# A change to a kernel

A Trainium2 kernel in raw Bass. Each change is traced through the code before it is run; then its result is given, and at the end why.

## The inputs

From the reference program:

~~~python
kernel_name = 'mk_adaln_d2_jaxref_r8_3e0628'
~~~

The reference program's inputs, by name, type and shape:

~~~text
L0_attn_x: float32 [8, 512, 128]
L0_attn_w: float32 [128]
L0_attn_u: float32 [128]
L0_attn_time_mix_k: float32 [1, 1, 128]
L0_attn_time_mix_v: float32 [1, 1, 128]
L0_attn_time_mix_r: float32 [1, 1, 128]
L0_attn_Wk: float32 [128, 128]
L0_attn_Wv: float32 [128, 128]
L0_attn_Wr: float32 [128, 128]
L0_attn_Wo: float32 [128, 128]
L0_ffn_weight: float32 [128, 128]
L0_ffn_bias: float32 [128]
L0_c: float32 [8, 128]
L0_wmod: float32 [128, 768]
L1_attn_w_cq: float32 [128, 96]
L1_attn_g_qnorm: float32 [96]
L1_attn_w_dq_nope: float32 [96, 512]
L1_attn_w_dq_rope: float32 [96, 1024]
L1_attn_w_ckv: float32 [128, 32]
L1_attn_g_kvnorm: float32 [32]
L1_attn_w_dk_nope: float32 [32, 512]
L1_attn_w_dv: float32 [32, 512]
L1_attn_w_krope: float32 [128, 64]
L1_attn_w_imp: float32 [128, 1]
L1_attn_w_selk: float32 [128, 1536]
L1_attn_w_selv: float32 [128, 512]
L1_attn_w_wink: float32 [128, 1536]
L1_attn_w_winv: float32 [128, 512]
L1_attn_w_gate: float32 [128, 3]
L1_attn_w_proj: float32 [512, 128]
L1_ffn_wf: float32 [128, 128]
L1_ffn_uf: float32 [128, 128]
L1_ffn_bf: float32 [128]
L1_ffn_wi: float32 [128, 128]
L1_ffn_ui: float32 [128, 128]
L1_ffn_bi: float32 [128]
L1_ffn_wc: float32 [128, 128]
L1_ffn_uc: float32 [128, 128]
L1_ffn_bc: float32 [128]
L1_ffn_wo: float32 [128, 128]
L1_ffn_uo: float32 [128, 128]
L1_ffn_bo: float32 [128]
L1_ffn_in_c: float32 [128]
L1_c: float32 [8, 128]
L1_wmod: float32 [128, 768]
~~~

## The kernel

This version passes the check below. Parts that the changes do not touch are left out, as marked.

~~~python
from contextlib import ExitStack
import concourse.bass as bass
import numpy as np
from concourse import mybir
ALU = mybir.AluOpType
ACT = mybir.ActivationFunctionType
F32 = mybir.dt.float32
BF16 = mybir.dt.bfloat16
FP16 = mybir.dt.float16
FP8 = mybir.dt.float8e4
AX_X = mybir.AxisListType.X
ds = bass.ds
P = 128
B, T = 8, 512
NT = T // P
HALF_B = B // 2
HEADS, NOPE, ROPE, VH = 16, 32, 64, 32
HALF = ROPE // 2
QD = NOPE + ROPE
HG = P // NOPE
# ... lines 21 to 26 stand in the diff
FP6_TO_FP8 = 1.0 / 64
WIDE = [("c", 2 * B), ("vecs", 11), ("gap", 31), ("ident", P), ("wkT", P), ("wvT", P), ("wrT", P), ("woT", P), ("ffn", P),
        ("cqkv", QL + KVL), ("kr", ROPE), ("krsw", ROPE), ("gate", 3), ("imp", 1),
        ("selk", 3 * NG * P), ("selv", HEADS * VH), ("wink", 3 * NG * P), ("winv", HEADS * VH), ("proj", NG * P),
        ("wfT", P), ("ufT", P), ("wiT", P), ("uiT", P), ("wcT", P), ("ucT", P), ("wo2T", P), ("uoT", P),
        ("cos", T), ("sin", T), ("mask", T), ("iota", KEEP)]
# ... lines 33 to 38 left out
DQ_N = 3 * NG * P
KV_N = 2 * HEADS * VH
LAT_N = DQ_N + 1
# ... lines 42 to 55 stand in the diff
RU = GU // GR
T_LAG, D_LAG = 2, 2
PV_TALL, PV_LOW = 10, 14
# ... lines 59 to 79 stand in the diff
        out += [(at, name, q + 1) for at, name in zip(proj, PROJ)]
    out += [(at, name, 0) for at, name in extra]
    return sorted((q * GU + at, name, k) for at, name, k in out)
SLOTS = {(3, "mid"): "cqkv", (3, "end"): "kr", (4, "end"): "nqT",
         (5, "mid"): "x1q", (5, "out"): "x2q", (5, "end"): "nq",
         (6, "mid"): "vw", (6, "out"): "x1k", (6, "end"): "rank",
         (7, "top"): "sel", (7, "next"): "ks", (7, "out"): "x2k", (7, "end"): "nk3",
         (8, "top"): "nk1", (8, "mid"): "vl", (8, "out"): "gates"}
START = [(n, name, 0) for n, name in enumerate(SLOTS.values())]
FIRST = group_tasks(0, 0, first=True)
# ... lines 90 to 95 left out
class Turn:
    def __init__(self, tasks, i=0):
        self.tasks, self.i = tasks, i
        self.index = {(name, k): n for n, (_, name, k) in enumerate(tasks)}
        before = [] if tasks is START else START if tasks is FIRST else START + FIRST
        loops = tasks is FULL or tasks is LAST
        self.filled0 = len(before) + loops * i * len(FULL)
# ... lines 103 to 105 left out
        self.units = units(self.groups)
        self.p0 = i * NG + 1 if loops else 0
        self.u0 = i * (NG * GU) + GU if loops else 0
# ... lines 109 to 111 left out
        self.nb = i + 1 if loops else 0
        self.first, self.last = tasks is FIRST, tasks is LAST
# ... lines 114 to 116 left out
    def filled(self, name, k=0):
        return self.filled0 + (self.index[name, k] + 1)
    def read(self, name, k=0):
        n = self.index[name, k]
        who = READER.get(name, "act")
        return (self.act0 if who == "act" else self.dve0) + readers(self.tasks[:n + 1], who)
    def at(self, step, who=None):
# ... lines 124 to 127 left out
    def g(self, k):
        return (self.g0 + k) % NG
# ... lines 130 to 132 left out
        at = self.c0 + r % (NG * GR) * (NT * HG)
        return slice(at, at + NT * HG)
    def score_bank(self, s):
        return (s if self.first else s + GU) % 3
    def rows(self, s, at):
        r, late = divmod(s - at, RU)
# ... lines 139 to 147 left out
class Steps:
    def __init__(self, eng, sem):
        self.eng, self.sem, self.base, self.n, self.total = eng, sem, 0, 0, 0
    def loop(self, i, per_turn):
        self.base, self.n, self.per = self.total + i * per_turn, 0, per_turn
    def end_loop(self, turns):
        assert self.n == self.per, f"{self.sem}: {self.n} steps in a turn, not {self.per}"
# ... lines 155 to 163 left out
    def settle(self, n=None):
        self.eng.wait_ge(self.sem, self.base + (self.n if n is None else n))
def build(nc, wide_d, mods_d, lat_d, x_d, out_d):
    with ExitStack() as ctx:
        def sb(name, shape, dt=F32):
            return ctx.enter_context(nc.sbuf_tensor(name, shape, dt))
        def sem(name):
            return ctx.enter_context(nc.semaphore(name))
        bank = [ctx.enter_context(nc.psum_tensor(f"bank{n}", [P, 512], F32)) for n in range(8)]
        W = sb("W", [P, WIDE_N])
        def w(name, lo=0, n=None):
            at, size = WIDE_AT[name]
            return W[:, at + lo:at + lo + (size - lo if n is None else n)]
# ... lines 177 to 179 left out
        X = sb("X", [P, B * T])
# ... lines 181 to 185 left out
        gates = sb("gates", [P, B, 3])
# ... lines 187 to 210 left out
        cv = Carve()
        hTc = cv(T)
        latT = cv(T)
# ... lines 214 to 221 stand in the diff
        gi = cv(T)
        c_st = cv(T)
        own = cv.at
# ... lines 225 to 230 left out
        hA = cv(T + 16)[:, 0:T + 2]
        pp = cv(T + 16)[:, 0:T + 2]
        aa = cv(T + 16)[:, 0:T + 2]
# ... lines 234 to 240 stand in the diff
        z = cv(NT, P)
        ev = cv(T)
        num = cv(T)
# ... lines 244 to 253 left out
        xd = cv(NT, P)
        xdT = cv(T)
        q8 = cv(P).bitcast(FP8)
# ... lines 257 to 263 stand in the diff
        Pb = cv(4, T)
        PT = [cv(HG, 7 * P), cv(HG, 3 * P)]
        p2 = cv(T)
        p2T = w("wkT", 0, 4 * P)
# ... lines 268 to 280 left out
        cv = Carve()
        cv.at = own
# ... lines 283 to 378 left out
        s_kr = sem("shared_key_rotated")
        s_rope = sem("rotated_ready")
        s_ksd = sem("selected_keys_ready")
        s_krA = sem("shared_key_moved_even")
        s_krB = sem("shared_key_moved_odd")
        s_ksm = sem("selected_keys_moved")
        s_lq = sem("rotated_queries_moved")
        s_lx = sem("rotated_keys_moved")
        s_ln = sem("q_and_latent_parts_moved")
# ... lines 388 to 390 left out
        s_max = sem("row_max_ready")
        s_p = sem("probs_ready")
# ... lines 393 to 400 left out
        s_nrm = sem("row_normed")
        s_comb = sem("group_combined")
# ... lines 403 to 413 stand in the diff
        s_tga = sem("last_gates_read")
        s_op = sem("out_in_psum")
# ... lines 416 to 420 left out
        def turned(turn, k):
            _, h, _, tiles = turn.units[k]
# ... lines 423 to 425 left out
        def turned_bank(turn, k):
            tiles = turn.units[k][3]
# ... lines 428 to 431 left out
        def _(sp):
            c_at = WIDE_AT["ident"][0] + P
            sp.dma_start(W[:, 0:c_at], wide_d[:, 0:c_at]).then_inc(s_mods, 16)
            sp.dma_start(wmod, mods_d.rearrange("p (l n) -> p l n", l=2)).then_inc(s_mods, 16)
            mid = WIDE_AT["cqkv"][0]
            sp.dma_start(W[:, c_at:mid], wide_d[:, c_at:mid]).then_inc(s_wide, 16)
            xv = x_d.rearrange("b (j p) c -> p b j c", p=P)
            for b in range(B):
                sp.dma_start(X[:, b * T:(b + 1) * T].rearrange("p (j c) -> p j c", c=P), xv[:, b]).then_inc(s_x if b else s_x0, 16)
            sp.dma_start(W[:, mid:], wide_d[:, mid:]).then_inc(s_late, 16)
            sp.dma_start(LW[:], lat_d).then_inc(s_late, 16)
            def lay(stage, dst, part, moved):
                for j in range(HG):
                    sp.dma_start(dst[part * NOPE:(part + 1) * NOPE, j, :],
                                 stage[j * NOPE:(j + 1) * NOPE, :]).then_inc(moved, 16)
            def lay_queries(turn, k):
                par, p = turn.g(k) % 2, turn.p0 + k
                sp.wait_ge(s_rope, p * 2 + 1)
                lay(stX1, Qb[par], 1, s_lq)
                lay(stX2, Qb[par], 2, s_lq)
# ... lines 452 to 458 stand in the diff
            def lay_keys(turn, k):
                par, p = turn.g(k) % 2, turn.p0 + k
                sp.wait_ge(s_rope, p * 2 + 2)
                lay(stX1, Kb[1][par], 1, s_lx)
                lay(stX2, Kb[1][par], 2, s_lx)
                sp.wait_ge(s_ga, turn.read("nk3", k))
# ... lines 465 to 471 stand in the diff
                    lay_shared_odd(shared)
                lay_latent_queries(turn, k)
                lay_keys(turn, k)
                lay_latent_keys(turn, k)
            def lay_selected():
                for part in range(3):
                    for j in range(HG):
                        sp.dma_start(KS[part * NOPE:(part + 1) * NOPE, :, j, :],
                                     ksp[j * NOPE:(j + 1) * NOPE, part]).then_inc(s_ksm, 16)
# ... lines 481 to 487 stand in the diff
            lay_latent_queries(start, 0)
            sp.wait_ge(s_ksd, 1)
            lay_selected()
# ... lines 491 to 504 stand in the diff
            lay_group(turn, 2)
            o_v = out_d.rearrange("b (j p) c -> p b j c", p=P)
            for b in range(B):
                sp.wait_ge(s_ob, b + 1)
                sp.dma_start(o_v[:, b], ob[:, b]).then_inc(s_st, 16)
            sp.wait_ge(s_st, 16 * B)
        @block.gpsimd
        def _(pool):
# ... lines 513 to 525 left out
            def deviation(b, n, seen, moments, used, made):
# ... lines 527 to 534 left out
                pool.tensor_tensor(moves[:, n], nmean, devs[:, n], ALU.mult).then_inc(made, 1)
                pool.wait_ge(made, b + 1)
# ... lines 537 to 552 left out
            def modulate_ffn(b):
                pool.wait_ge(s_n2, b + 1)
                step(pool.tensor_tensor(h2, h2, modrow[:, b % 2:b % 2 + 1, 2].to_broadcast([P, NT, P]), ALU.mult))
                step.settle()
# ... lines 557 to 564 stand in the diff
                if kind == "k":
                    pool.wait_ge(s_lq, p * (16 * 2 * HG) + 16 * 2 * HG)
                elif turn.tasks is not START:
# ... lines 568 to 587 stand in the diff
                step(pool.tensor_tensor(rr, ss, epsc[:, 1:3], ALU.add))
                step.settle()
                pool.tensor_tensor(rr, rr, mhalf.rearrange("p (a j) -> p a j", a=2), ALU.pow).then_inc(s_rr, 1)
            def gate_proj(b):
                for g in range(NG):
                    gate_row = garow1[:, ds(b, 1)].rearrange("p a c -> p (a c)")
                    made = pool.tensor_tensor(projg[:, g], w("proj", g * P, P), gate_row, ALU.mult)
                made.then_inc(s_projg, 1)
            ones_hv = one[:].rearrange("p (h v) -> p h v", h=1).to_broadcast([P, NT * HG, VH])
            def repeat(turn, r):
# ... lines 598 to 601 left out
                elif not turn.first:
                    pool.wait_ge(s_comb, turn.p0 + q)
                row = inv[:, r % 2].rearrange("p (n o) -> p n o", o=1).to_broadcast([P, NT * HG, VH])
                pool.tensor_tensor(ivX.rearrange("p (n v) -> p n v", v=VH), row, ones_hv, ALU.mult).then_inc(s_ix, 1)
# ... lines 606 to 645 left out
            rope(turn, "q", 1)
            rope(turn, "k", 1)
# ... lines 648 to 654 stand in the diff
                rope(turn, "k", 1)
                repeat(turn, 0)
# ... lines 657 to 660 left out
                pool.wait_ge(s_g, turn.filled("vw", 2))
# ... lines 662 to 673 left out
                pool.wait_ge(s_g, turn.filled("op", NG - 2))
# ... lines 675 to 688 left out
        def _(act):
            A = act.activation
            act.wait_ge(s_mods, 32)
            A(silt, w("c"), ACT.Tanh, scale=0.5).then_inc(s_tc, 1)
            act.wait_ge(s_wide, 16)
            A(nwn, vec("w"), ACT.Exp).then_inc(s_ew, 1)
            def row_read(b):
# ... lines 696 to 698 left out
                A(modrow[:, b % 2].rearrange("p a c -> p (a c)"), bank[4][:], ACT.Copy).then_inc(s_rowsa, 1)
            def output_gates(n):
                act.wait_ge(s_gt, n + 1)
                A(garow1[:, n * HALF_B:(n + 1) * HALF_B].rearrange("p b c -> p (b c)"), bank[7][:], ACT.Copy).then_inc(s_gproj, 1)
# ... lines 703 to 713 left out
            def mix_input(b):
# ... lines 715 to 717 left out
                A(hA[:, 1:T + 1], bank[0][:], ACT.Identity, bias=modc[:, 0, b:b + 1], scale=modc[:, 1, b:b + 1]).then_inc(s_h, 1)
            def receptance(b):
# ... lines 720 to 722 left out
                A(tr, bank[3][:], ACT.Tanh, scale=0.5).then_inc(s_tr, 1)
            def exponentials(b):
# ... lines 725 to 730 left out
                A(ex[:, 3], qd, ACT.Relu, bias=nwn).then_inc(s_arg, 1)
                act.wait_ge(s_arg, b + 1)
                A(ex[:, 0:2], ex[:, 0:2], ACT.Exp, scale=-1.0)
                A(ex[:, 2:4], ex[:, 2:4], ACT.Exp, scale=-1.0).then_inc(s_exp, 1)
# ... lines 735 to 739 left out
            def ffn_input(b):
# ... lines 741 to 743 left out
                A(xdT, bank[0][:], ACT.Copy).then_inc(s_xdTr, 1)
# ... lines 745 to 756 left out
            def read(turn, name, k):
                act.wait_ge(s_g, turn.filled(name, k))
                G, p, g = bank[7], turn.p0 + k, turn.g(k)
# ... lines 760 to 772 stand in the diff
                elif name == "nk3":
                    positive(s_lk, p * (16 * HG))
                    last = A(stM, G[:], ACT.Copy)
                elif name in ("vw", "vl"):
                    positive(s_pv, (p - 1) * (2 * GR))
                    last = A(V[int(name == "vw")][g % 2].rearrange("p t c -> p (t c)"), G[:], ACT.Copy)
                elif name == "sel":
                    last = A(sel4, G[:, 0:KEEP], ACT.Identity,
                             bias=modc[:, 6, ds(turn.nb, 1)], scale=modc[:, 7, ds(turn.nb, 1)])
                elif name == "cqkv":
                    if not turn.tasks is START:
                        act.wait_ge(s_c, turn.nb)
# ... lines 785 to 791 left out
                elif name == "z3T":
                    last = A(HT[:, (B - 1) * T:], G[:], ACT.Identity, bias=modc[:, 6, B - 1:B],
                             scale=modc[:, 7, B - 1:B], accum_out=hsum[:, B - 1:B])
                    last.then_inc(s_ga, 1)
                    act.wait_ge(s_ga, turn.read("z3T"))
                    act.sem_inc(s_h3, 1)
                    return
                elif name == "vs":
# ... lines 800 to 822 stand in the diff
                        read(turn, *task)
                    if turn.first and s == 5:
                        normed_attention(B - 1)
                    if turn.first and s in (2, 16):
                        half = s // 16
                        mine = gates[:, half * HALF_B:(half + 1) * HALF_B]
                        act.wait_ge(s_gs, half + 1)
                        A(mine, mine, ACT.Exp, scale=1.0 / T).then_inc(s_ge, 1)
                    k = s - T_LAG
                    if turn.n0 <= k < n_units and MOVER[turn.units[k][3][0]] == "act":
                        act.wait_ge(s_pT, u0 + (k + 1))
                        positive(s_pv, turn.half_free(k))
# ... lines 835 to 854 stand in the diff
                            at_p += n
                        done.then_inc(s_p, 1)
                    r, late, known = turn.rows(s, MOVE)
                    if known and late == 0:
# ... lines 859 to 869 stand in the diff
                if name and READER.get(name, "act") == "act":
                    read(start, name, 0)
            act.wait_ge(s_setup, 1)
            row_read(0)
            for b in range(-2, B + 1):
# ... lines 875 to 891 left out
                if 0 <= b + 1 < B:
                    exponentials(b + 1)
# ... lines 894 to 902 stand in the diff
            for name in TAIL:
                if READER.get(name, "act") == "act":
                    read(turn, name, 0)
            for n, (gate, bias, scale) in enumerate(((gf, hbf, 0.5), (gi, hbi, 0.5), (gg, vec("bc"), 1.0))):
                act.wait_ge(s_tg, n + 1)
                A(gate, bank[n][:], ACT.Tanh, bias=bias, scale=scale).then_inc(s_tga, 1)
            for b in range(B):
# ... lines 910 to 912 left out
                A(ho[:, b % 4], bank[out_bank[b]][:], ACT.Tanh, bias=vec("bo")).then_inc(s_ho, 1)
        @block.vector
        def _(v):
            step = Steps(v, s_dve)
            TS, TT, STT, CP = v.tensor_scalar, v.tensor_tensor, v.scalar_tensor_tensor, v.tensor_copy
# ... lines 918 to 936 left out
            def quantise(b, src):
                nb = NT * P // MXB
# ... lines 939 to 951 left out
                TT(codes, blocks, mxi_(nb, 1).to_broadcast([P, nb, MXB]), ALU.mult, saturate=False).then_inc(s_codes, 1)
            def quantise_weight():
                wT, nb = w("ffn"), P // MXB
# ... lines 955 to 1032 left out
            def maxima(b):
# ... lines 1034 to 1038 left out
                TT(qd, bank[1][:], pp[:, 0:T], ALU.subtract).then_inc(s_qd, 1)
            def wkv(b):
# ... lines 1041 to 1062 left out
                STT(rw, tr, 1.0, num, ALU.add, ALU.mult).then_inc(s_rw, 1)
# ... lines 1064 to 1105 left out
            def tokens(b, j):
                return TS(zc[:, j], X[:, ds(b * T + j * P, P)], stat1[:, ds(b * NT + j, 1), 0],
                          stat1[:, ds(b * NT + j, 1), 1], ALU.subtract, ALU.mult)
            def pick(b, j):
                return TS(onehot[:, j], w("iota"), rankT[:, j, ds(b, 1)], None, ALU.is_equal)
            def read(turn, name, k):
                v.wait_ge(s_g, turn.filled(name, k))
                G = bank[7]
                if name == "o2":
# ... lines 1115 to 1120 stand in the diff
                    v.wait_ge(s_gd, turn.read("score"))
                elif name == "gates":
                    mine = gates[:, turn.first * HALF_B:(turn.first + 1) * HALF_B]
                    CP(mine, G[:, 0:3 * HALF_B].rearrange("p (n b) -> p b n", b=HALF_B)).then_inc(s_gd, 1)
                    v.wait_ge(s_gd, turn.read("gates"))
                    step(v.tensor_reduce(gmx, mine, AX_X, ALU.max))
                    step.settle()
                    TT(mine, mine, gmx.rearrange("p (b o) -> p b o", o=1).to_broadcast([P, HALF_B, 3]), ALU.subtract).then_inc(s_gs, 1)
                elif name == "rank":
                    half = turn.first * HALF_B
                    ranks = G[:].rearrange("p (j b r) -> p j b r", j=NT, r=NOPE)[:, :, :, 0]
                    CP(rankT[:, :, half:half + HALF_B], ranks).then_inc(s_gd, 1)
                    v.wait_ge(s_gd, turn.read("rank"))
                elif name == "op":
                    TT(X[:, ds(turn.b * T, T)], X[:, ds(turn.b * T, T)], G[:], ALU.add).then_inc(s_gd, 1)
                else:
                    kp = G[:, 0:3 * NG * KEEP].rearrange("p (a g k) -> p a g k", a=3, g=NG)
                    cosk = w("cos", 0, KEEP).rearrange("p (o k) -> p o k", o=1).to_broadcast([P, NG, KEEP])
                    sink = w("sin", 0, KEEP).rearrange("p (o k) -> p o k", o=1).to_broadcast([P, NG, KEEP])
                    step(TT(ksp[:, 1], kp[:, 1], cosk, ALU.mult))
                    step(TT(kst, kp[:, 2], sink, ALU.mult))
                    step.settle()
                    step(TT(ksp[:, 1], ksp[:, 1], kst, ALU.subtract))
                    step.settle()
                    step(TT(ksp[:, 2], kp[:, 1], sink, ALU.mult))
                    step(TT(kst, kp[:, 2], cosk, ALU.mult))
                    CP(ksp[:, 0], kp[:, 0]).then_inc(s_gd, 1)
                    step.settle()
                    TT(ksp[:, 2], ksp[:, 2], kst, ALU.add).then_inc(s_ksd, 1)
            def normed_out(b):
                v.wait_ge(s_rstd, b + 1)
                v.wait_ge(s_ksm, (b + 1 if isinstance(b, int) else b + 2) * (16 * 3 * HG))
                for j in range(NT):
                    made = TS(z4[:, j], X[:, ds(b * T + j * P, P)], mv[:, j, 0:1], rstd[:, j:j + 1], ALU.subtract, ALU.mult)
                made.then_inc(s_z4, 1)
# ... lines 1156 to 1163 left out
            def cell_new(before):
                step.settle(before)
                TS(c_st, gf, 0.5, None, ALU.mult).then_inc(s_c, 1)
            def attend(turn):
                n_units, u0, r0, p0 = len(turn.units), turn.u0, turn.r0, turn.p0
                mark = {}
                def gate_of(q, a):
# ... lines 1171 to 1177 stand in the diff
                def selected_sums(q):
                    v.wait_ge(s_p2, p0 + (q + 1))
                    mark["l2"] = step(v.tensor_reduce(l2, p2v, AX_X, ALU.add))
                def selected_inverse():
                    step.settle(mark["l2"])
                    mark["l2"] = step(v.reciprocal(l2, l2))
                def selected_normed(q):
# ... lines 1185 to 1190 stand in the diff
                    if not (turn.first and r < 2):
                        v.wait_ge(s_ix, r0 + (r - 1))
                    step(v.reciprocal(inv[:, r % 2], lsum[:, turn.row_cols(r)]))
                    step.settle()
                    TS(inv[:, r % 2], inv[:, r % 2], gate_of(q, 2 * a), None, ALU.mult).then_inc(s_inv, 1)
                def row_normed(r):
# ... lines 1197 to 1199 left out
                    if a == 0 and not turn.first:
                        v.wait_ge(s_g, turn.filled("op", q - 1))
                    TT(wcT if a else ocT, bank[5][:], ivT, ALU.mult).then_inc(s_nrm, 1)
                def row_added(r):
                    q, a = divmod(r, GR)
                    if a == 1:
                        v.wait_ge(s_nrm, r0 + (r + 1))
                        TT(ocT, ocT, wcT, ALU.add).then_inc(s_comb, 1)
                        v.wait_ge(s_comb, p0 + (q + 1))
                for s in range(turn.n1):
                    task = turn.at(s - 1, "dve")
                    if task:
                        read(turn, *task)
                    if s < n_units:
                        _, _, a, tiles = turn.units[s]
                        v.wait_ge(s_qk, u0 + (s + 1))
                        if not (turn.first and s < 4):
# ... lines 1217 to 1226 stand in the diff
                    k = s - D_LAG
                    if turn.n0 <= k < n_units and MOVER[turn.units[k][3][0]] == "dve":
                        v.wait_ge(s_pT, u0 + (k + 1))
# ... lines 1230 to 1233 left out
                    for at, row_part in ((INVERT, row_inverted), (NORM, row_normed), (ADD, row_added)):
                        r, late, known = turn.rows(s, at)
# ... lines 1236 to 1239 left out
                    if turn.first:
# ... lines 1241 to 1250 left out
                            gates_normed(1)
                            top_counted()
                        if s == 19:
# ... lines 1254 to 1267 stand in the diff
                        if at == 13:
                            v.wait_ge(s_c, turn.nb)
                        tokens(turn.nb, at - 13)
                    if g == 2 and at == 17:
                        for j in range(NT):
                            last = pick(turn.nb, j)
# ... lines 1274 to 1276 left out
                    if g == 0 and not turn.first:
                        if at == 0:
                            step(CP(gtc[:, 1], gates[:, ds(turn.nb, 1)].rearrange("p b n -> p (b n)")))
                        if at == 9:
                            v.wait_ge(s_gd, turn.read("op", q - 1))
# ... lines 1282 to 1337 left out
            def gates_normed(half):
# ... lines 1339 to 1345 left out
                if half == 0:
                    step.settle()
                    step(CP(gtc[:, 1], gates[:, 0]))
            attend(Turn(FIRST))
# ... lines 1350 to 1356 stand in the diff
            step.end_loop(B - 1)
            step(CP(gtc[:, 0], gates[:, B - 1]))
            turn = Turn(LAST, B - 1)
            attend(turn)
            read(turn, "op", NG - 2)
            v.wait_ge(s_gd, turn.read("op", NG - 2))
# ... lines 1363 to 1368 left out
            v.wait_ge(s_c, B + 1)
# ... lines 1370 to 1374 left out
            def out_added(b):
                v.wait_ge(s_oT, b + 1)
                TT(ob[:, b].rearrange("p j c -> p (j c)"), X[:, b * T:(b + 1) * T], bank[out_bank[b]][:], ALU.add).then_inc(s_ob, 1)
# ... lines 1378 to 1383 left out
        def _(pe):
            MM = pe.matmul
            ident = w("ident")
# ... lines 1387 to 1416 left out
            def project_mixes(b):
                pe.wait_ge(s_h, b + 1)
                for n, (name, s_out, s_free) in enumerate((("wkT", s_k, s_qd), ("wvT", s_v, s_vr), ("wrT", s_r, s_tr))):
# ... lines 1420 to 1422 left out
                    MM(bank[1 + n][:], wpast[:, n], hA[:, 0:T], start=False, stop=True).then_inc(s_out, 1)
# ... lines 1424 to 1450 left out
            def score(dst, b):
# ... lines 1452 to 1462 left out
            def fill(turn, name, k):
                n = turn.index[name, k]
                if n > 0:
                    _, before, kb = turn.tasks[n - 1]
                    pe.wait_ge(s_gd if READER.get(before) else s_ga, turn.read(before, kb))
                elif turn.tasks is not START:
                    pe.wait_ge(s_ga, turn.act0)
                    pe.wait_ge(s_gd, turn.dve0)
# ... lines 1471 to 1474 left out
                elif name == "rank":
                    pe.wait_ge(s_rank, 2 if turn.first else 1)
# ... lines 1477 to 1490 left out
                elif name == "sel":
                    pe.wait_ge(s_zc, turn.nb + 1)
# ... lines 1493 to 1497 left out
                elif name == "cqkv":
                    pe.wait_ge(s_hTc, turn.nb + 1)
                    for j in range(NT):
                        last = MM(G[:, j * P:(j + 1) * P], hTc[:, j * P:(j + 1) * P], w("cqkv"), start=True, stop=True)
                elif name == "nqT":
                    pe.wait_ge(s_nq, turn.nb + 1)
                    last = turn4(G, lat)
                elif name == "vs":
                    for j in range(HG):
                        mine = w("selv").rearrange("p (g j v) -> p g j v", g=NG, j=HG)[:, :, j]
                        last = MM(G[j * KEEP:(j + 1) * KEEP, 0:NG * VH].rearrange("p (g v) -> p g v", g=NG), sel4, mine,
                                  start=True, stop=True)
                elif name == "vw":
                    for t in range(NT):
                        last = MM(G[:, t * P:(t + 1) * P], hTc[:, t * P:(t + 1) * P], w("winv", g * P, P),
                                  start=True, stop=True)
                elif name == "vl":
# ... lines 1515 to 1525 stand in the diff
                    if g == 0:
                        pe.wait_ge(s_projg, turn.b + 1)
                    for t in range(NT):
                        last = MM(G[:, t * P:(t + 1) * P], ocT[:, (NT - 1 - t) * P:(NT - t) * P], projg[:, g],
                                  start=True, stop=True)
                elif name == "z4T":
                    pe.wait_ge(s_z4, turn.b + 1)
                    last = turn4(G, z4)
                elif name in ("gf", "gi", "gc"):
                    pe.wait_ge(s_c, turn.b + 1)
# ... lines 1536 to 1539 left out
                last.then_inc(s_g, 1)
            turn4 = turn
            def attend(turn):
                n_units, u0, p0 = len(turn.units), turn.u0, turn.p0
                def values(r, low, c):
                    q, a = divmod(r, GR)
                    if c == 0:
                        if low == 0:
                            done = turn.r0 + r
                            if not (isinstance(done, int) and done == 0):
                                pe.wait_ge(s_nrm, done)
                            else:
                                pe.wait_ge(s_scr, 1)
                            if a == 0:
                                pe.wait_ge(s_ga, turn.read("vl", q) if ("vl", q) in turn.index else turn.act0)
# ... lines 1555 to 1565 left out
                def spread(r):
                    pe.wait_ge(s_ix, turn.r0 + (r + 1))
                    done = turn.r0 + r
                    if not (isinstance(done, int) and done == 0):
                        pe.wait_ge(s_iv, done)
                    for n in range(NT):
                        last = pe.transpose(bank[6][:, n * P:(n + 1) * P], ivX[:, n * P:(n + 1) * P], ident)
                    last.then_inc(s_sp, 1)
                for s in range(turn.n1):
                    if s < n_units:
                        q, h, a, tiles = turn.units[s]
                        g = turn.g(q)
# ... lines 1578 to 1584 stand in the diff
                                pe.wait_ge(s_krB, turn.b * (16 * HG) + 16 * HG)
                        if s % GU == RU:
                            pe.wait_ge(s_lx, (p0 + q) * (16 * 2 * HG) + 16 * 2 * HG)
# ... lines 1588 to 1605 stand in the diff
                        if known and c < parts:
                            values(r, low, c)
                    r, late, known = turn.rows(s, SPREAD)
                    if known and late == 0:
                        spread(r)
                    k = s - T_LAG
                    if turn.n0 <= k < n_units:
                        tiles = turn.units[k][3]
                        pe.wait_ge(s_p, u0 + (k + 1))
                        if not (turn.first and k < 2):
                            before = turn.units[(k - 2) % GU][3][0]
# ... lines 1617 to 1633 left out
            for b in range(-2, B + 1):
# ... lines 1635 to 1649 left out
                if 0 <= b - 2 < HALF_B:
                    score(bank[5], b - 2).then_inc(s_sc, 1)
                if 0 <= b < B - 1:
                    rows(b + 1)
                if -1 <= b < 1:
# ... lines 1655 to 1661 stand in the diff
            def gate_past(n, name):
                MM(bank[n][:], w(f"u{name}T"), c_st, start=True, stop=False)
            def gate_now(n, name):
                MM(bank[n][:], w(f"w{name}T"), HT[:, (B - 1) * T:], start=False, stop=True).then_inc(s_tg, 1)
            def out_first(b):
                MM(bank[out_bank[b]][:], w("wo2T"), HT[:, b * T:(b + 1) * T], start=True, stop=False)
            def out_cell(b):
                MM(bank[out_bank[b]][:], w("uoT"), c_st, start=False, stop=True).then_inc(s_op, 1)
# ... lines 1670 to 1675 left out
            pe.wait_ge(s_p, all_units)
            pe.wait_ge(s_c, B)
# ... lines 1678 to 1688 left out
            pe.wait_ge(s_ga, last_turn.read("z4T"))
# ... lines 1690 to 1695 left out
            pe.wait_ge(s_c, B + 1)
# ... lines 1697 to 1702 left out
def _wide(d):
# ... lines 1704 to 1711 left out
    cos = np.tile(np.cos(angle).T, (HG, 1)).astype(np.float32)
    sin = np.tile(np.sin(angle).T, (HG, 1)).astype(np.float32)
# ... lines 1714 to 1750 left out
~~~

## The check

Each version is built for the chip and then run in the instruction-level simulator with its race detector on. The run must end, and the outputs must be finite and agree with the reference within bounds. A version can fail by a data race, a semaphore race, a deadlock, NaN or inf, wrong values, a read of memory that it has not written, or a refusal by the build. The simulator fills memory that was never written with NaN and refuses most reads of bytes that still belong to an earlier tile.

## Change 1, to the kernel above

~~~diff
--- before.py
+++ after.py
@@ -21,6 +21,7 @@
 NG = HEADS // HG
 QL, KVL = 96, 32
 KEEP = 32
+RT_PAD = 6
 MXB = 32
 LN_EPS, RMS_EPS = 1e-5, 1e-6
 MASKED = -1e30
@@ -42,14 +43,11 @@
 STEPS = ((3,), (2,)), ((1, 0),)
 def units(groups):
     return [(q, h, a, tiles) for q in range(groups) for a in range(2) for half in STEPS for h in range(HG) for tiles in half]
-def scores_at(a, t):
-    return KEEP if a == 0 and t < NT - 1 else 0
-def laid(a, tiles):
+def laid(tiles):
     at, out = 0, []
     for t in reversed(tiles):
-        lo = scores_at(a, t)
-        out.append((t, (t + 1) * P, lo, at))
-        at += lo + (t + 1) * P + (lo if t == 0 else 0)
+        out.append((t, (t + 1) * P, at))
+        at += (t + 1) * P
     return out[::-1]
 GU = len(units(1))
 GR = 2
@@ -59,21 +57,21 @@
 INVERT, SPREAD, MOVE, NORM, ADD = 12, 14, 15, 16, 17
 MOVER = {3: "dve", 2: "act", 1: "dve"}
 PROJ = ["x1q", "x2q", "nq", "x1k", "x2k", "nk3", "nk1", "vw", "vl"]
-READER = {"op": "dve", "ks": "dve", "o2": "dve", "rank": "dve", "score": "dve", "gates": "dve"}
+READER = {"op": "dve", "s2": "dve", "ks": "dve", "o2": "dve", "rank": "dve", "score": "dve", "gates": "dve"}
 def group_tasks(q, g, last=False, first=False):
-    steps, proj, extra = {"op": 8, "p2T": 18, "o2": 20}, (0, 2, 4, 6, 7, 9, 11, 13, 15), []
+    steps, proj, extra = {"op": 8, "s2": 10, "o2": 20}, (0, 1, 3, 6, 7, 5, 11, 13, 15), []
     if g == 0:
-        steps, proj = {"op": 7, "p2T": 18, "o2": 20}, (0, 1, 3, 5, 6, 9, 10, 21, 22)
+        steps, proj = {"op": 7, "s2": 10, "o2": 20}, (0, 1, 3, 6, 8, 5, 9, 21, 22)
         extra = [(7, "z3T"), (11, "score"), (12, "vs"), (13, "gates"), (21, "rank")] if first else [(12, "z4T"), (14, "gf"), (15, "gi"), (19, "gc")]
     if first:
-        proj = (0, 1, 3, 5, 6, 9, 10, 14, 16)
+        proj = (0, 1, 3, 6, 8, 5, 9, 14, 16)
     if g == 2 and not last:
-        proj = (0, 1, 3, 5, 6, 9, 10, 11, 12)
+        steps["s2"], proj = 9, (0, 1, 3, 6, 7, 5, 10, 11, 12)
         extra = [(15, "cqkv"), (17, "kr"), (19, "sel"), (21, "ks"), (22, "nqT")]
     if g == 3 and not last:
-        proj = (1, 2, 4, 6, 7, 10, 11, 13, 15)
+        proj = (1, 2, 4, 6, 7, 5, 11, 13, 15)
         extra = [(22, "vs")]
-    out = [(steps["p2T"], "p2T", q), (steps["o2"], "o2", q)]
+    out = [(steps["s2"], "s2", q), (steps["o2"], "o2", q)]
     if not first:
         out += [(steps["op"], "op", q - 1)]
     if not (last and g == NG - 1):
@@ -214,8 +212,9 @@
         lat = cv(NT, P)
         zc = cv(NT, P)
         stX1, stX2, stN, stM = cv(T), cv(T), cv(T), cv(T)
-        rt = cv(4, T)
-        Qb, Kb, V = [cv(HG, T)], [[cv(HG, KEEP + T)], [cv(HG, T)]], [[cv(NT, HG * VH)], [cv(NT, HG * VH)]]
+        rt = [cv(T), cv(T + RT_PAD)[:, RT_PAD:], cv(T + 32 - RT_PAD)[:, 0:T], cv(T + RT_PAD)[:, RT_PAD:]]
+        cv(32 - RT_PAD)
+        Qb, Kb, V = [cv(HG, T)], [[cv(HG, T)], [cv(HG, T)]], [[cv(NT, HG * VH)], [cv(NT, HG * VH)]]
         vsbd = cv(NG, HG, VH)
         KS = cv(NG, HG, KEEP)
         sel4 = cv(KEEP)
@@ -234,7 +233,7 @@
         bb = cv(T + 16)[:, 0:T + 2]
         qd = cv(T)
         ex = cv(4, T)
-        late = own + 3 * HG * T + HG * KEEP + NT * P
+        late = own + 3 * HG * T + NT * P
         assert cv.at <= late
         cv.at = late
         z3 = cv(NT, P)
@@ -257,7 +256,7 @@
         cv = Carve()
         cv.at = own
         Qb.append(cv(HG, T))
-        Kb[0].append(cv(HG, KEEP + T))
+        Kb[0].append(cv(HG, T))
         Kb[1].append(cv(HG, T))
         V[0].append(cv(NT, HG * VH))
         V[1].append(cv(NT, HG * VH))
@@ -403,11 +402,10 @@
         s_g = sem("shared_bank_filled")
         s_ga = sem("shared_bank_read_by_act")
         s_gd = sem("shared_bank_read_by_dve")
-        s_ksc = sem("selected_keys_in_group_buffer")
-        s_s2 = sem("selected_scores_ready")
         s_s2m = sem("selected_scores_shifted")
         s_p2 = sem("selected_probs_ready")
         s_p2n = sem("selected_probs_normed")
+        s_p2t = sem("selected_probs_turned")
         s_z4 = sem("z4_ready")
         s_c = sem("cell_ready")
         s_tg = sem("last_gates_in_psum")
@@ -452,7 +450,7 @@
             def lay_shared_odd(b):
                 sp.wait_ge(s_krA, b * (16 * HG) + 16 * HG)
                 for j in range(HG):
-                    sp.dma_start(Kb[0][1][NOPE:QD, j, KEEP:], Kb[0][0][NOPE:QD, j, KEEP:]).then_inc(s_krB, 16)
+                    sp.dma_start(Kb[0][1][NOPE:QD, j], Kb[0][0][NOPE:QD, j]).then_inc(s_krB, 16)
             def lay_latent_queries(turn, k):
                 sp.wait_ge(s_ga, turn.read("nq", k))
                 lay(stN, Qb[turn.g(k) % 2], 0, s_ln)
@@ -465,7 +463,7 @@
                 lay(stM, Kb[1][par], 0, s_lk)
             def lay_latent_keys(turn, k):
                 sp.wait_ge(s_ga, turn.read("nk1", k))
-                lay(stN, Kb[0][turn.g(k) % 2][:, :, KEEP:], 0, s_ln)
+                lay(stN, Kb[0][turn.g(k) % 2], 0, s_ln)
             def lay_group(turn, k, shared=None):
                 lay_queries(turn, k)
                 if shared is not None:
@@ -481,7 +479,7 @@
             def lay_shared(b):
                 sp.wait_ge(s_kr, b + 1)
                 for j in range(HG):
-                    sp.dma_start(Kb[0][0][NOPE:QD, j, KEEP:], stX1[0:ROPE]).then_inc(s_krA, 16)
+                    sp.dma_start(Kb[0][0][NOPE:QD, j], stX1[0:ROPE]).then_inc(s_krA, 16)
             lay_shared(0)
             start = Turn(START)
             lay_queries(start, 0)
@@ -491,14 +489,18 @@
             lay_latent_keys(start, 0)
             lay_keys(start, 0)
             lay_group(Turn(FIRST), 1, shared=0)
-            with sp.Fori(0, B - 1) as i:
+            for i in range(B - 1):
                 turn = Turn(FULL, i)
                 lay_group(turn, 1)
                 lay_group(turn, 2)
+                lay_shared(i + 1)
+                lay_queries(turn, 3)
+                lay_latent_queries(turn, 3)
                 sp.wait_ge(s_ksd, i + 2)
+                sp.wait_ge(s_g, turn.filled("s2", 2))
                 lay_selected()
-                lay_shared(i + 1)
-                lay_group(turn, 3)
+                lay_keys(turn, 3)
+                lay_latent_keys(turn, 3)
                 lay_group(turn, 4, shared=i + 1)
             turn = Turn(LAST, B - 1)
             lay_group(turn, 1)
@@ -557,8 +559,8 @@
                 pool.tensor_tensor(h2, h2, modrow[:, b % 2:b % 2 + 1, 1].to_broadcast([P, NT, P]), ALU.add).then_inc(s_h2m, 1)
             def rope(turn, kind, k):
                 pool.wait_ge(s_ga, turn.read("x2" + kind, k))
-                step(pool.tensor_tensor(rt[:, 2], rt[:, 0], w("cos"), ALU.mult))
-                step(pool.tensor_tensor(rt[:, 3], rt[:, 1], w("sin"), ALU.mult))
+                step(pool.tensor_tensor(rt[2], rt[0], w("cos"), ALU.mult))
+                step(pool.tensor_tensor(rt[3], rt[1], w("sin"), ALU.mult))
                 step.settle()
                 p = turn.p0 + k
                 use = p * 2 + (0 if kind == "q" else 1)
@@ -568,20 +570,20 @@
                     pool.wait_ge(s_lx, p * (16 * 2 * HG))
                 if turn.g(k) == 0 and kind == "q":
                     pool.wait_ge(s_krA, turn.nb * (16 * HG) + 16 * HG)
-                step(pool.tensor_tensor(stX1, rt[:, 2], rt[:, 3], ALU.subtract))
-                step(pool.tensor_tensor(rt[:, 0], rt[:, 0], w("sin"), ALU.mult))
-                step(pool.tensor_tensor(rt[:, 1], rt[:, 1], w("cos"), ALU.mult))
-                step.settle()
-                pool.tensor_tensor(stX2, rt[:, 0], rt[:, 1], ALU.add).then_inc(s_rope, 1)
+                step(pool.tensor_tensor(stX1, rt[2], rt[3], ALU.subtract))
+                step(pool.tensor_tensor(rt[0], rt[0], w("sin"), ALU.mult))
+                step(pool.tensor_tensor(rt[1], rt[1], w("cos"), ALU.mult))
+                step.settle()
+                pool.tensor_tensor(stX2, rt[0], rt[1], ALU.add).then_inc(s_rope, 1)
                 pool.wait_ge(s_rope, use + 1)
             def shared_key(turn, moved):
                 pool.wait_ge(s_ga, turn.read("kr"))
-                step(pool.tensor_tensor(rt[0:ROPE, 2], rt[0:ROPE, 0], w("cos")[0:ROPE], ALU.mult))
-                step(pool.tensor_tensor(rt[0:ROPE, 3], rt[0:ROPE, 1], w("sin")[0:ROPE], ALU.mult))
+                step(pool.tensor_tensor(rt[2][0:ROPE], rt[0][0:ROPE], w("cos")[0:ROPE], ALU.mult))
+                step(pool.tensor_tensor(rt[3][0:ROPE], rt[1][0:ROPE], w("sin")[0:ROPE], ALU.mult))
                 step.settle()
                 if moved is not None:
                     pool.wait_ge(s_lx, moved * (16 * 2 * HG))
-                pool.tensor_tensor(stX1[0:ROPE], rt[0:ROPE, 2], rt[0:ROPE, 3], ALU.add).then_inc(s_kr, 1)
+                pool.tensor_tensor(stX1[0:ROPE], rt[2][0:ROPE], rt[3][0:ROPE], ALU.add).then_inc(s_kr, 1)
                 pool.wait_ge(s_kr, turn.nb + 1)
             def rms(turn):
                 pool.wait_ge(s_ga, turn.read("cqkv"))
@@ -648,7 +650,7 @@
             repeat(turn, 0)
             repeat(turn, 1)
             step.end_part()
-            with pool.Fori(0, B - 1) as i:
+            for i in range(B - 1):
                 step.loop(i, STEPS_POOL_C)
                 turn = Turn(FULL, i)
                 rope(turn, "q", 1)
@@ -760,13 +762,13 @@
                 if name == "kr":
                     if not turn.tasks is START:
                         act.wait_ge(s_rope, (turn.p0 + 3) * 2)
-                    A(rt[0:ROPE, 0], G[0:ROPE], ACT.Copy)
-                    last = A(rt[0:ROPE, 1], G[ROPE:P], ACT.Copy)
+                    A(rt[0][0:ROPE], G[0:ROPE], ACT.Copy)
+                    last = A(rt[1][0:ROPE], G[ROPE:P], ACT.Copy)
                 elif name[0] == "x":
                     positive(s_rope, p * 2 + (name[2] == "k"))
                     if name == "x1q" and g == 0:
                         act.wait_ge(s_kr, turn.nb + 1)
-                    last = A(rt[:, int(name[1]) - 1], G[:], ACT.Copy)
+                    last = A(rt[int(name[1]) - 1], G[:], ACT.Copy)
                 elif name in ("nq", "nk1"):
                     positive(s_ln, (p * 2 + (name == "nk1")) * (16 * HG))
                     last = A(stN, G[:], ACT.Copy)
@@ -800,23 +802,18 @@
                     for j in range(HG):
                         q = slice(j * KEEP, (j + 1) * KEEP)
                         last = A(vsbd[q, :, j], G[q, 0:NG * VH].rearrange("p (g v) -> p g v", g=NG), ACT.Copy)
-                elif name == "p2T":
-                    last = A(p2T, G[:], ACT.Copy)
                 elif name == "z4T":
                     last = A(HT[:, ds(turn.b * T, T)], G[:], ACT.Identity, bias=modc[:, 9, ds(turn.b, 1)],
                              scale=modc[:, 10, ds(turn.b, 1)])
                 else:
                     act.wait_ge(s_c, turn.b + 1)
+                    if name == "gc":
+                        act.wait_ge(s_p2t, turn.p0 + NG)
                     gate, bias, scale = {"gf": (gf, hbf, 0.5), "gi": (gi, hbi, 0.5), "gc": (gg, vec("bc"), 1.0)}[name]
                     last = A(gate, G[:], ACT.Tanh, bias=bias, scale=scale)
                 last.then_inc(s_ga, 1)
-            def selected_keys(turn, k):
-                if turn.g(k) == 0:
-                    act.wait_ge(s_ksm, turn.nb * (16 * 3 * HG) + 16 * 3 * HG)
-                A(Kb[0][turn.g(k) % 2][0:QD, :, 0:KEEP], KS[0:QD, turn.g(k)], ACT.Copy).then_inc(s_ksc, 1)
             def attend(turn):
                 n_units, u0 = len(turn.units), turn.u0
-                p2h = p2.rearrange("p (t j k) -> p j t k", t=NT, j=HG)
                 for s in range(turn.n1):
                     task = turn.at(s - 1, "act")
                     if task:
@@ -835,20 +832,9 @@
                         A(turned(turn, k), turned_bank(turn, k), ACT.Copy).then_inc(s_pa, 1)
                     if s < n_units:
                         q, h, a, tiles = turn.units[s]
-                        B_ = bank[turn.score_bank(s)]
                         act.wait_ge(s_max, u0 + (s + 1))
-                        if turn.g(q) == 1 and s % GU == 1:
-                            act.wait_ge(s_c, turn.b + 1)
-                        done, at_p = None, 0
-                        for t, n, lo, at in laid(a, tiles):
-                            if lo:
-                                picked = slice(0, NT, NT - 1) if t == 0 else slice(t, t + 1)
-                                m = 2 if t == 0 else 1
-                                scores = B_[:, at:at + m * (KEEP + P)].rearrange("p (m x) -> p m x", m=m)[:, :, 0:KEEP]
-                                made = A(p2h[:, h, picked], scores, ACT.Copy)
-                                if h == HG - 1 and t == 0:
-                                    made.then_inc(s_s2, 1)
-                        for t, n, lo, at in laid(a, tiles):
+                        at_p = 0
+                        for t, n, _ in laid(tiles):
                             c = turn.col(s, t)
                             here = Pb[:, s % 4, at_p:at_p + n]
                             done = A(here, here, ACT.Exp, bias=nmax[:, c:c + 1], scale=-1.0, accum_out=lsum[:, c:c + 1])
@@ -859,11 +845,9 @@
                         act.wait_ge(s_sp, turn.r0 + (r + 1))
                         positive(s_nrm, turn.r0 + r)
                         A(ivT, bank[6][:], ACT.Copy).then_inc(s_iv, 1)
-                    if s < n_units and s % GU == 14:
+                    if s < n_units and s % GU == 13:
                         act.wait_ge(s_s2m, turn.p0 + (s // GU + 1))
                         A(p2, p2, ACT.Exp).then_inc(s_p2, 1)
-                    if s < n_units and s % GU == 18 and ("nq", s // GU + 1) in turn.index:
-                        selected_keys(turn, s // GU + 1)
             start = Turn(START)
             def slot(b, where):
                 name = SLOTS.get((b, where))
@@ -894,9 +878,8 @@
                 slot(b, "out")
                 if 0 <= b < B:
                     normed_ffn(b)
-            selected_keys(start, 0)
             attend(Turn(FIRST))
-            with act.Fori(0, B - 1) as i:
+            for i in range(B - 1):
                 attend(Turn(FULL, i))
             turn = Turn(LAST, B - 1)
             attend(turn)
@@ -1115,6 +1098,8 @@
                     v.wait_ge(s_nrm, (turn.p0 + k) * GR + 1)
                     TT(ocT, ocT, G[:], ALU.add).then_inc(s_gd, 1)
                     v.wait_ge(s_gd, turn.read("o2", k))
+                elif name == "s2":
+                    v.transpose(p2, G[:]).then_inc(s_gd, 1)
                 elif name == "score":
                     step(CP(top, G[:]))
                     CP(marked, G[:]).then_inc(s_gd, 1)
@@ -1171,7 +1156,7 @@
                     return gtc[:, int(turn.first or q == NG - 1), a:a + 1]
                 p2v = p2.rearrange("p (n k) -> p n k", k=KEEP)
                 def selected_shifted(q):
-                    v.wait_ge(s_s2, p0 + (q + 1))
+                    v.wait_ge(s_gd, turn.read("s2", q))
                     step(v.tensor_reduce(nm2, p2v, AX_X, ALU.max, negate=True))
                     step.settle()
                     TT(p2v, p2v, nm2.rearrange("p (n o) -> p n o", o=1).to_broadcast([P, 16, KEEP]), ALU.add).then_inc(s_s2m, 1)
@@ -1185,6 +1170,15 @@
                     step.settle(mark["l2"])
                     STT(p2v, p2v, gate_of(q, 1), l2.rearrange("p (n o) -> p n o", o=1).to_broadcast([P, 16, KEEP]),
                         ALU.mult, ALU.mult).then_inc(s_p2n, 1)
+                def selected_turned(q):
+                    v.wait_ge(s_p2n, p0 + (q + 1))
+                    if q > 0:
+                        v.wait_ge(s_g, turn.filled("o2", q - 1))
+                    elif not turn.first:
+                        v.wait_ge(s_g, turn.filled0)
+                    for t in range(NT):
+                        last = v.transpose(p2T[:, (NT - 1 - t) * P:(NT - t) * P], p2[:, t * P:(t + 1) * P])
+                    last.then_inc(s_p2t, 1)
                 def row_inverted(r):
                     q, a = divmod(r, GR)
                     v.wait_ge(s_p, u0 + RU * (r + 1))
@@ -1217,10 +1211,10 @@
                             v.wait_ge(s_pT, u0 + (s - 3))
                         v.sem_inc(s_seen, 1)
                         at_p = 0
-                        for t, n, lo, at in laid(a, tiles):
+                        for t, n, at in laid(tiles):
                             c = turn.col(s, t)
                             last = v.tensor_tensor_reduce(Pb[:, s % 4, at_p:at_p + n],
-                                                          bank[turn.score_bank(s)][:, at + lo:at + lo + n],
+                                                          bank[turn.score_bank(s)][:, at:at + n],
                                                           w("mask", T - n), -1.0, 3e38, ALU.add, ALU.min, nmax[:, c:c + 1])
                             at_p += n
                         last.then_inc(s_max, 1)
@@ -1254,14 +1248,16 @@
                             top_ranked()
                     q, at = divmod(s, GU)
                     g = turn.g(q)
-                    if at == 13:
+                    if at == 12:
                         selected_shifted(q)
+                    if at == 14:
+                        selected_sums(q)
                     if at == 15:
-                        selected_sums(q)
+                        selected_inverse()
                     if at == 16:
-                        selected_inverse()
+                        selected_normed(q)
                     if at == 17:
-                        selected_normed(q)
+                        selected_turned(q)
                     if turn.last:
                         continue
                     if g == 2 and 13 <= at < 13 + NT:
@@ -1350,7 +1346,7 @@
             TS(c_st, vec("in_c").to_broadcast([P, T]), 1.0, None, ALU.mult).then_inc(s_c, 1)
             step.settle()
             step.end_part()
-            with v.Fori(0, B - 1) as i:
+            for i in range(B - 1):
                 step.loop(i, STEPS_C)
                 step(CP(gtc[:, 0], gates[:, ds(i, 1)].rearrange("p b n -> p (b n)")))
                 attend(Turn(FULL, i))
@@ -1515,11 +1511,13 @@
                     for t in range(NT):
                         last = MM(G[:, t * P:(t + 1) * P], latT[QL:P, t * P:(t + 1) * P],
                                   LW[QL:P, HEADS * VH + g * P:HEADS * VH + (g + 1) * P], start=True, stop=True)
-                elif name == "p2T":
-                    pe.wait_ge(s_p2n, p + 1)
-                    for t in range(NT):
-                        last = pe.transpose(G[:, (NT - 1 - t) * P:(NT - t) * P], p2[:, t * P:(t + 1) * P], ident)
+                elif name == "s2":
+                    if g == 0:
+                        pe.wait_ge(s_ksm, turn.nb * (16 * 3 * HG) + 16 * 3 * HG)
+                    for j in range(HG):
+                        last = MM(G[j * KEEP:(j + 1) * KEEP], KS[0:QD, g, j], Qb[g % 2][0:QD, j], start=True, stop=True)
                 elif name == "o2":
+                    pe.wait_ge(s_p2t, p + 1)
                     last = MM(G[:], vsbd[:, g].rearrange("p j v -> p (j v)"), p2T, start=True, stop=True)
                 elif name == "op":
                     pe.wait_ge(s_comb, p + 1)
@@ -1578,7 +1576,6 @@
                         if s % GU == 0:
                             pe.wait_ge(s_lq, (p0 + q) * (16 * 2 * HG) + 16 * 2 * HG)
                             pe.wait_ge(s_ln, (p0 + q) * (16 * 2 * HG) + 16 * 2 * HG)
-                            pe.wait_ge(s_ksc, p0 + (q + 1))
                             if g == 0:
                                 pe.wait_ge(s_krA, turn.nb * (16 * HG) + 16 * HG)
                             if g == 1:
@@ -1588,18 +1585,11 @@
                             pe.wait_ge(s_lk, (p0 + q) * (16 * HG) + 16 * HG)
                         if s >= 3 or not turn.first:
                             before = s - 2 if s < 2 else s - 3
-                            _, _, a3, tiles3 = turn.units[before]
-                            pe.wait_ge(s_p if scores_at(a3, tiles3[0]) else s_max, u0 + (before + 1))
+                            pe.wait_ge(s_max, u0 + (before + 1))
                         B_ = bank[turn.score_bank(s)]
                         query = lambda t: Qb[g % 2][0:QD, h, t * P:(t + 1) * P]
-                        for t, n, lo, at in laid(a, tiles):
-                            skip = 0 if lo or a else KEEP
-                            last = MM(B_[:, at:at + lo + n], query(t), Kb[a][g % 2][0:QD, h, skip:skip + lo + n],
-                                      start=True, stop=True)
-                            if lo and t == 0:
-                                at += lo + n
-                                last = MM(B_[:, at:at + KEEP], query(NT - 1), Kb[0][g % 2][0:QD, h, 0:KEEP],
-                                          start=True, stop=True)
+                        for t, n, at in laid(tiles):
+                            last = MM(B_[:, at:at + n], query(t), Kb[a][g % 2][0:QD, h, 0:n], start=True, stop=True)
                         last.then_inc(s_qk, 1)
                     for low, at, parts in ((0, PV_TALL, 4), (1, PV_LOW, 2)):
                         r, c, known = turn.rows(s, at)
@@ -1655,7 +1645,7 @@
                     output_gates(b + 1)
                 slot(b, "end")
             attend(Turn(FIRST))
-            with pe.Fori(0, B - 1) as i:
+            for i in range(B - 1):
                 attend(Turn(FULL, i))
             last_turn = Turn(LAST, B - 1)
             attend(last_turn)
~~~

### Trace

1. Hunks, in diff order.
 - `RT_PAD` added; `laid` loses its selected-key columns.
 - Task tables: "p2T" becomes "s2" (DVE-read, step 10, or 9 when g==2); "nk3" moves to step 5.
 - `rt` becomes four padded carves; `Kb[0]` loses KEEP columns; `late` shrinks by 128 columns.
 - Semaphores `s_ksc` and `s_s2` go; `s_p2t` arrives.
 - SP: key slices lose `KEEP:`; `lay_selected` moves into group k=2 behind `s_g`; four `Fori` loops become Python `for`.
 - Pool: `rt` indexing. ACT: the p2T read, score copies and `selected_keys` go; "gc" waits on `s_p2t`; the p2 Exp moves to step 13.
 - DVE: "s2" read by transpose; `selected_turned` added; selected stages at 12, 14, 15, 16, 17.
 - PE: "s2" fill from `KS` and `Qb`; "o2" waits on `s_p2t`; score-bank reuse waits on `s_max` only.

2. Do two tasks of one group share a step? Default: 0,1,3,6,7,5,11,13,15 with 8,10,20. g0 in FULL: 0,1,3,6,8,5,9,21,22 with 7,10,20,12,14,15,19. FIRST: 0,1,3,6,8,5,9,14,16 with 10,20,7,11,12,13,21. g2: 0,1,3,6,7,5,10,11,12 with 8,9,20,15,17,19,21,22. g3: 1,2,4,6,7,5,11,13,15 with 8,10,20,22. All are distinct, and indices come from the sorted list.

3. Does "nk3" ahead of x1k break `stM`? The ACT read keeps `positive(s_lk, p * (16 * HG))`, which needs only earlier groups' moves. SP still sends it after stX2 in `lay_keys`. The x1k read needs the query rope, which does not depend on nk3. No cycle arises.

4. Layout of "s2". `MM(G[j * KEEP:(j + 1) * KEEP], KS[0:QD, g, j], Qb[g % 2][0:QD, j]` has K=96, M=32, N=512, at partitions 0, 32, 64, 96: legal starts, one bank. G[32j+k, t]. The Trainium skill (VectorE page) says the VectorE transpose works in 32×32 blocks, so p2[32j+t%32, 32*(t//32)+k] = G[32j+k, t]. `p2v` with n=16 then reduces over the 32 keys of one query and head. `selected_turned` transposes each 128-column block back and writes it at `(NT - 1 - t) * P`, the same tile order as the removed PE transposes. Values agree.

5. Who orders the operands of "s2"? Qb: PE waits for `s_lq` and `s_ln` at s%GU==0 of the same group, earlier on PE; QD=96 rows are all laid. KS: the wait for `(nb+1)*192` is taken at g==0, and g=1,2,3 follow on the in-order PE. Rewriting KS: FULL has k=0..3 as g=1,2,3,0, so `turn.filled("s2", 2)` is the g=3 fill, the last user of the old KS. This closes.

6. Can that SP wait hang? PE must reach step 10 of k=2. The fills before it are x1q, x2q, nq, nk3, x1k, x2k (k=3) and op. They need `s_kr`, the query rope, `s_krA` and the older lays. `lay_shared(i + 1)`, `lay_queries` and `lay_latent_queries` for k=3 all precede the wait. Rope "k" needs `s_lq` of k=3, also issued. The first step needing later SP work is nk1's follow-up or the next group. No cycle.

7. p2 chain. DVE s=11 reads s2 (s=10 for g2); s=12 waits `s_gd` and shifts; ACT s=13 exponentiates after `s_s2m`; DVE 14 sums after `s_p2`; 15 inverts; 16 norms into `s_p2n`; 17 waits for it and turns. DVE step 14 needs ACT step 13, which needs DVE max 13: forward only. The step count stays three, so the `STEPS_C` assertion holds.

8. p2T reuse: q>0 waits `filled("o2", q-1)`; q=0 waits `filled0`, which covers the prior turn's o2 at step 20. At FIRST the space held phase-one weights, read by PE and Pool earlier than the s2 fill. "o2" waits `p + 1` on `s_p2t`, one per group. The "gc" wait p0+4 is met by k=3's turn at step 17, before step 20.

9. Removed ACT `wait_ge(s_c, turn.b + 1)` at g==1 guarded p2 against the cell. The writer is now DVE; `cell_new` and its `step.settle(before)` are DVE too. Part of the cell is left out.

10. Score banks: ACT no longer reads them, so `s_max` is the last reader. The carve changes by +64 and −128 columns twice, and `late` still equals Qb+Kb+Kb+V[0] = 3*HG*T+512 past own.

11. Unrolling makes i an int. Which lines look at that? `done == 0` is unaffected, as r0>0 in FULL. `v.wait_ge(s_ksm, (b + 1 if isinstance(b, int) else b + 2) * ...)` is affected: `normed_out(i)` now waits (i+1)*192 where the loop used (i+2)*192. The move of batch i+1 out of `ksp` happens in k=2. Is z4 then written beside that DMA? This matters only if z4 shares bytes with ksp; both declarations are left out.

12. Other orderings for step 11: PE's g0 s2 fill waits (i+2)*192, and DVE's read of it at s=11 follows `s_g`. So a `normed_out` at step 11, after the task read, is ordered. One at step 10 comes before that read. The op read is at s=8, its wait at 9, and the z4T fill at 12, so 10 and 11 are both open; the calling line is left out. The old path through `s_ksc` and `s_qk` ordered it already at step 0; that path is gone.

13. Weighing: the printed lines close layout, deadlock, KS, p2 and p2T. The only weak point is the off-by-one `s_ksm` wait, which by itself leaves a data race possible between the SP move of ksp and the z4 write if they alias and `normed_out` runs before s=11. The printed lines do not establish it. The riskiest new access, the KS rewrite, is closed by `sp.wait_ge(s_g, turn.filled("s2", 2))`. The forecast is a pass, with a data race as the main alternative.

Verdict before the run: it passes the check (chance of passing: 60 in 100).

### Result

The version passed the check. It also gave the right result on a Trainium2 chip.

## Why change 1 passed

A near version deadlocked:

~~~text
DeadlockException: Deadlock detected!
simulate(): machine quiescent with 6 timeline(s) still parked — deadlock:
  Core 0: DVE waits for PE, PE waits for ACT, ACT waits for DVE.
  Core 0: DVE is stuck at I-8766 (EventSemaphore, just before kernel.py:1215): scores_ready (Sem172) is 112 and must be >= 113. PE I-16436 (Matmult, kernel.py:1591) would add 1, but comes 3 instructions after I-16432, where PE is stuck; 655 more instructions would add to it.
[cut]
~~~

From that version to this one:

~~~diff
--- before.py
+++ after.py
@@ -808,5 +808,6 @@
                 else:
                     act.wait_ge(s_c, turn.b + 1)
-                    act.wait_ge(s_p2t, turn.p0 + NG)
+                    if name == "gc":
+                        act.wait_ge(s_p2t, turn.p0 + NG)
                     gate, bias, scale = {"gf": (gf, hbf, 0.5), "gi": (gi, hbi, 0.5), "gc": (gg, vec("bc"), 1.0)}[name]
                     last = A(gate, G[:], ACT.Tanh, bias=bias, scale=scale)
~~~

The easiest place to break is the new ACT wait `act.wait_ge(s_p2t, turn.p0 + NG)`. `turn.p0 + NG` is the count reached when group k=3 runs `selected_turned`, at step 17. In that group "gf" is filled at step 14, "gi" at 15 and "gc" at 19, and ACT reads a task one step later. `if name == "gc":` therefore puts the wait at step 20, after DVE's step 17.

The near version waited for all three gates. Its message fits: in the first FULL turn u0 is 24, so `scores_ready` 113 is unit s=88, that is 3*24+16, DVE's step 16 of k=3. DVE has not reached step 17, so `s_p2t` lacks its last increment. ACT, reading "gf" at step 15, waits for it. PE waits for ACT, likely for `s_ga` of "gf" before filling "gi": ACT has already raised `s_p` through s=86, which is all that PE's waits for `k = s - T_LAG` need before unit 88. The message does not name the semaphore. DVE waits for PE's scores.

The rule comes from the code and the message: a wait in an in-order queue must not need a step that depends on that queue's later work. The wait likely stands in for the removed ACT read of p2T, which was filled at step 18 and so read at step 19. What `gg` overlaps is not printed.

The rest holds too: `KS` is rewritten only after `sp.wait_ge(s_g, turn.filled("s2", 2))`, and the block transposes agree.

The trace in hindsight. The forecast was right. Step 8 decided it: "met by k=3's turn at step 17, before step 20" recounts correctly, and is just what the near version violates for "gf" and "gi". It did not ask what `gg` shares with p2. Step 13 named the `KS` rewrite as riskiest; that access is closed as step 5 says. Step 1 miscounts: five `Fori` loops become Python `for` (SP, Pool, ACT, DVE and PE), not four, and only three of the four `rt` carves are padded, since `rt[0]` is a plain `cv(T)`. Neither slip bears on the verdict. Step 9 partly, and steps 11 and 12 on aliasing and the calling line of `normed_out`, rested on left-out lines. The weaker `s_ksm` count is in the passing version; the pass means the race detector found no fault there, without showing whether separate bytes or another order is the reason.

To carry over. When a change replaces an engine's own read by a semaphore wait, compare the step at which each reader that takes the wait runs with the step at which the last increment is made, and check that the increment does not depend on later work of the waiting engine.
